# A change to a kernel

A Trainium2 kernel in raw Bass. Each change is traced through the code before it is run; then its result is given, and at the end why.

## The kernel

This version passes the check below. Parts that the changes do not touch are left out, as marked.

~~~python
import math
from contextlib import ExitStack
import numpy as np
import concourse.bass as bass
from concourse import mybir
F32 = mybir.dt.float32
BF16 = mybir.dt.bfloat16
F16 = mybir.dt.float16
I32 = mybir.dt.int32
ALU = mybir.AluOpType
ACT = mybir.ActivationFunctionType
AX = mybir.AxisListType.X
P = 128
# ... lines 14 to 16 left out
LN_EPS = 1e-05
class Sizes:
    def __init__(self, x, dst, Wk, Wa, w_time):
        self.N, self.IN = x.shape
        self.E = dst.shape[0]
        self.T, _, self.PROJ = Wk.shape
        self.TD = w_time.shape[0]
        self.OUT = Wa.shape[1] // 2
        self.H = 4
# ... lines 26 to 31 stand in the diff
        self.NBT = -(-used // (2 * self.B)) * 2
        self.NTT = self.NBT * self.B
        self.CN = self.N // P
        self.CE = self.E // P
        self.REST = self.E - self.CE * P
        self.SG = 16
        self.LN = self.SG // 2
# ... lines 39 to 49 left out
        self.KW = self.PROJ + self.TD
        self.TW = self.KW + self.DK + self.PROJ
# ... lines 52 to 62 left out
def chain(eng, sem, base=0):
    n = [0]
    def link(ins):
        n[0] += 1
        ins.then_inc(sem, 1)
        eng.wait_ge(sem, base + n[0])
    return link, n
def bc(ap, axis, count):
    shape = list(ap.shape)
    shape.insert(axis, count)
    return ap.unsqueeze(axis).broadcast_to(shape)
class Scope:
    held = []
    def __init__(self, nc, ctx, tag):
        self.nc, self.ctx, self.tag = nc, ctx, tag
    def sb(self, name, shape, dt=F32):
        return self.ctx.enter_context(self.nc.sbuf_tensor(f"{self.tag}_{name}", shape, dt))
    def pb(self, name, shape=(P, 512), dt=F32):
        return self.ctx.enter_context(self.nc.psum_tensor(f"{self.tag}_{name}", list(shape), dt))
    def sem(self, name):
        self.held.append(self.nc.alloc_semaphore(f"{self.tag}_{name}"))
        return self.held[-1]
    @classmethod
    def retire(cls, nc):
        nc.clear_and_free_semaphores(cls.held)
        cls.held = []
        nc.all_engine_barrier()
def constants(nc, k, S):
    with ExitStack() as ctx:
        s = Scope(nc, ctx, "const")
        ramp_i = s.sb("ramp_i", [P, P], I32)
        s_pool = s.sem("pool")
        s_dve = s.sem("dve")
        block = ctx.enter_context(nc.Block())
        @block.gpsimd
        def _(pool):
            link, _ = chain(pool, s_pool)
            link(nc.gpsimd.memset(k.ident[:], 0.0))
            link(nc.gpsimd.affine_select(out=k.ident[:], in_=k.ident[:], compare_op=ALU.not_equal, fill=1.0,
                                         base=0, pattern=[[-1, P]], channel_multiplier=1))
            link(nc.gpsimd.iota(ramp_i[:], pattern=[[1, P]], base=0, channel_multiplier=0))
            link(nc.gpsimd.memset(k.ones[:], 1.0))
            link(nc.gpsimd.affine_select(out=k.below[:], in_=k.ones[:], compare_op=ALU.is_gt, fill=0.0,
                                         base=0, pattern=[[1, P]], channel_multiplier=-1))
        @block.vector
        def _(dve):
            link, _ = chain(dve, s_dve)
            dve.wait_ge(s_pool, 3)
# ... lines 111 to 117 stand in the diff
    parts = [(t, min(t + per, T)) for t in range(0, T, per)]
    with ExitStack() as ctx:
        s = Scope(nc, ctx, "group")
        ty = s.sb("ty", [P, NO], I32)
        ids = s.sb("ids", [P, NO], I32)
        none = s.sb("none", [P, NTT], I32)
        one = s.sb("one", [P, T, NO])
# ... lines 125 to 127 left out
        st = s.sb("st", [P, 6, T])
# ... lines 129 to 137 left out
        s_ids, s_ty, s_none, s_in, s_n, s_dve, s_one, s_sum, s_addr, s_scat, s_out = [
            s.sem(n) for n in ("ids", "ty", "none", "in", "n", "dve", "one", "sum", "addr", "scat", "out")]
        block = ctx.enter_context(nc.Block())
        NIN = 16 * ((CN > 0) + (RN > 0))
        @block.sync
        def _(sp):
            sp.wait_ge(s_ty, 1)
            if CN:
                sp.dma_start(ty[:, 0:CN], ntype[0:CN * P].rearrange("(p c) -> p c", p=P)).then_inc(s_in, 16)
            if RN:
                sp.dma_start(ty[0:RN, CN:CN + 1], ntype[CN * P:N].unsqueeze(1)).then_inc(s_in, 16)
            sp.wait_ge(s_none, 1)
            sp.dma_start(slots.rearrange("(p c) o -> p (c o)", p=P), none[:]).then_inc(s_n, 16)
# ... lines 151 to 156 stand in the diff
            if CN:
                nc.gpsimd.iota(ids[:, 0:CN], pattern=[[1, CN]], base=0, channel_multiplier=CN).then_inc(s_ids, 1)
            if RN:
                nc.gpsimd.iota(ids[:, CN:NO], pattern=[[0, 1]], base=CN * P, channel_multiplier=1).then_inc(s_ids, 1)
            pool.wait_ge(s_n, 16)
            pool.wait_ge(s_addr, 1)
            pool.wait_ge(s_ids, (CN > 0) + (RN > 0))
            for c in range(NO):
                nc.gpsimd.indirect_dma_start(slots, bass.IndirectOffsetOnAxis(addr[:, c:c + 1], 0), ids[:, c:c + 1], None,
                                             bounds_check=last_slot, oob_is_err=False).then_inc(s_scat, 16)
            pool.wait_ge(s_scat, 16 * NO)
        @block.tensor
        def _(pe):
            pe.wait_ge(s_one, 1)
            for n, (a, b) in enumerate(parts):
                w = (b - a) * NO
                x = one[:, a:b, :].rearrange("p t c -> p (t c)")
                nc.tensor.matmul(pB[n][:, 0:w], k.below[:], x, start=True, stop=True)
                last = nc.tensor.matmul(pC[n][:, 0:w], k.ones[:], x, start=True, stop=True)
            last.then_inc(s_sum, 1)
        @block.vector
        def _(dve):
            link, _ = chain(dve, s_dve)
            nc.vector.memset(ty[:], T).then_inc(s_ty, 1)
            nc.vector.memset(none[:], N).then_inc(s_none, 1)
# ... lines 182 to 184 left out
            nc.vector.tensor_tensor(one[:], bc(ty[:], 1, T), bc(k.ramp[:, 0:T], 2, NO), ALU.is_equal).then_inc(s_one, 1)
# ... lines 186 to 189 left out
            flat = "p t c -> p (t c)"
# ... lines 191 to 217 left out
def tile_types(nc, k, S, eng, n):
    _, types = nc.values_load_multi_w_load_instructions(
        k.ttype[0:1, bass.ds(n * S.B, S.B)], engines=[eng.engine], min_val=0, max_val=S.T - 1,
        skip_runtime_bounds_check_because="a tile's type")
    return types
def in_turns(eng, count, body):
    if count > 2:
        with eng.Fori(0, count // 2 - 1) as i:
            body(2 * i, 0, i, True)
# ... lines 227 to 266 stand in the diff
            def gather_x(n, h):
                pool.wait_ge(s_idx, n + 1)
                pool.sem_inc(s_turn, 1)
                for j in range(B):
                    nc.gpsimd.indirect_dma_start(xr[h][:, j, :], None, x, bass.IndirectOffsetOnAxis(idx[h][:, j:j + 1], 0),
                                                 bounds_check=last_node, oob_is_err=False).then_inc(s_g[h], 16)
            def body(n, h, turn, more):
                if more:
                    gather_x(n + 1, 1 - h)
                pool.wait_ge(s_kv, n + 1)
                pool.sem_inc(s_turn, 1)
                for j in range(B):
                    nc.gpsimd.indirect_dma_start(table, bass.IndirectOffsetOnAxis(idx[h][:, j:j + 1], 0), kv[h][:, j, :], None,
                                                 bounds_check=last_node, oob_is_err=False).then_inc(s_sc[h], 16)
            nc.gpsimd.memset(xr[1][:], 0.0)
            nc.gpsimd.memset(xr[0][:], 0.0).then_inc(s_clr, 1)
            pool.wait_ge(s_clr, 1)
# ... lines 284 to 286 left out
        def _(dve):
            link, _ = chain(dve, s_dve)
            dve.wait_ge(s_w, 16 * (3 * KC + 3))
# ... lines 290 to 299 left out
            nc.vector.memset(W[:, :, :, PROJ:QO], 0.0).then_inc(s_wq, 1)
        @block.tensor
        def _(pe):
            pe.wait_ge(s_wq, 1)
            def body(n, h, turn, more):
                types = tile_types(nc, k, S, nc.tensor, n)
                pe.wait_ge(s_g[h], 16 * B * (turn + 1))
                pe.wait_ge(s_xTc, 2 * n)
                for j in range(B):
                    for c in range(KC):
                        last = nc.tensor.transpose(pT[j // 2][:, j % 2, c * P:(c + 1) * P], xr[h][:, j, c * P:(c + 1) * P], k.ident[:])
                    if j % 2:
                        last.then_inc(s_xT, 1)
                pe.wait_ge(s_kv, n)
                for j in range(B):
                    if j % 2 == 0:
                        pe.wait_ge(s_xTc, 2 * n + j // 2 + 1)
# ... lines 317 to 320 left out
                    nc.tensor.matmul(pP[j][:, 0:WN], k.ones[0:1, :], bias[:].rearrange("p t n -> p (t n)")[:, bass.ds(types[j] * WN, WN)],
                                     start=False, stop=True).then_inc(s_p, 1)
            in_turns(pe, NBT, body)
        @block.scalar
        def _(act):
            def stage(n, h, turn):
                act.wait_ge(s_sc[h], 16 * B * turn)
                nc.scalar.activation(idx[h][:], k.nodes[:, bass.ds(n * B, B)], ACT.Copy).then_inc(s_idx, 1)
            def body(n, h, turn, more):
# ... lines 330 to 345 left out
        last = nc.vector.tensor_tensor(oh_hi[:, par, d], bc(piece[:, d, 1, bass.ds(col, S.SG)], 1, S.NO), ramp_hi[:], ALU.is_equal)
    return last
def sort_edges(nc, k, S, src, dst, edge_attr, recs, otile1, bys):
    CT, SG, NO = S.CT, S.SG, S.NO
# ... lines 350 to 365 left out
def count_owners(nc, k, S, src, dst, edge_attr, recs, otile1, own, piece, inval, ln, ramp_hi, oh_lo, oh_hi, tri, sel, block4, base):
    CT, CE, REST, SG, NO, NT, NPC = S.CT, S.CE, S.REST, S.SG, S.NO, S.NT, S.NPC
    NG = CT // SG
    LN = S.LN
    TC = -(-NT // 4)
    assert TC <= 512
    with ExitStack() as ctx:
# ... lines 373 to 379 left out
        st = s.sb("st", [P, 5, NO])
# ... lines 381 to 395 left out
        s_in, s_ea, s_dve, s_c, s_oh, s_h, s_hc, s_o, s_oc, s_ot, s_rec, s_pad, s_prep = [
            s.sem(n) for n in ("in", "ea", "dve", "c", "oh", "h", "hc", "o", "oc", "ot", "rec", "pad", "prep")]
        block = ctx.enter_context(nc.Block())
# ... lines 399 to 418 left out
        def _(act):
            act.wait_ge(s_ea, 32 if REST else 16)
            nc.scalar.activation(ln[:], ea[:, :, 0:3], ACT.Ln, bias=1.0)
# ... lines 422 to 526 left out
def place_edges(nc, k, S, recs, bys, own, piece, inval, ln, ramp_hi, oh_lo, oh_hi, tri, sel, block4, base):
    CT, SG, NO, NT, REC, LN = S.CT, S.SG, S.NO, S.NT, S.REC, S.LN
# ... lines 529 to 532 left out
    with ExitStack() as ctx:
# ... lines 534 to 550 left out
        pT = s.pb("pT", [P, LN, P], BF16)
# ... lines 552 to 554 left out
        s_stage, s_oh, s_rowp, s_rows, s_tps, s_tlo, s_l, s_selr, s_addr, s_link, s_turn, s_rec, s_whole = [
            s.sem(n) for n in ("stage", "oh", "rowp", "rows", "tps", "tlo", "l", "selr", "addr", "link", "turn", "rec", "whole")]
        s_b, s_eq, s_cnt, s_cur, s_low = [[s.sem(f"{n}{d}") for d in range(2)] for n in ("b", "eq", "cnt", "cur", "low")]
# ... lines 558 to 561 left out
        block = ctx.enter_context(nc.Block())
        @block.scalar
        def _(act):
            def stage(g, par):
                nc.scalar.activation(own_g[:, par], own[:, :, bass.ds(g * SG, SG)], ACT.Copy)
                nc.scalar.activation(piece_g[:, par, 0:4 * SG].rearrange("p (d a t) -> p d a t", d=2, a=2), piece[:, :, :, bass.ds(g * SG, SG)], ACT.Copy).then_inc(s_stage, 1)
# ... lines 568 to 580 left out
            def body(g, par, i, more):
# ... lines 582 to 603 left out
            def transposes(g, par, u):
                pe.wait_ge(s_oh, g + 1)
                pe.wait_ge(s_tlo, U * g + u)
                for t in range(LN):
                    last = nc.tensor.transpose(pT[:, t, :], oh_lo[:, par, u % 2, :, u // 2 * LN + t], k.ident_b[:])
                last.then_inc(s_tps, 1)
# ... lines 610 to 714 left out
            def body(g, par, i, more):
                pool.wait_ge(s_rec, g + 1)
                pool.wait_ge(s_addr, g + 2)
                pool.sem_inc(s_turn, 1)
                for t in range(SG):
                    nc.gpsimd.indirect_dma_start(recs, bass.IndirectOffsetOnAxis(addr[:, par, 0, t:t + 1], 0),
                                                 rec[:, par, t, :], None, bounds_check=last_slot,
                                                 oob_is_err=False).then_inc(s_scat[par], 16)
                pad(pad_at[:, par, :], s_scat[par])
# ... lines 724 to 727 left out
def angle_table(nc, k, S, s, w_time, b_time, blk):
    G, TD, REC = S.G, S.TD, S.REC
    F3 = 3 * TD
    wb = s.sb("wb", [1, 2 * TD])
    bq = s.sb("bq", [1, F3])
    s_w, s_dve, s_blk = s.sem("w"), s.sem("dve"), s.sem("blk")
    block = s.ctx.enter_context(nc.Block())
# ... lines 735 to 746 left out
    def _(dve):
        link, _ = chain(dve, s_dve)
        link(nc.vector.memset(blk[:], 0.0))
        dve.wait_ge(s_w, 32)
        link(nc.vector.tensor_scalar(wb[:, 0:2 * TD], wb[:, 0:2 * TD], 1.0 / (2 * math.pi), None, ALU.mult))
        nc.vector.tensor_scalar(bq[:].rearrange("p (a b) -> p a b", a=3), bc(wb[:, TD:2 * TD], 1, 3), 0.25, None, ALU.add).then_inc(s_blk, 1)
# ... lines 753 to 756 left out
def exchange(nc, k, S, w_time, b_time, table, recs, spill, mid, runs, bys):
    NT, G, DK, PROJ, TD, H, NO, N, RC, REC = S.NT, S.G, S.DK, S.PROJ, S.TD, S.H, S.NO, S.N, S.RC, S.REC
# ... lines 759 to 766 left out
    RW = TD + S.TW + TD
    RQ = TD + S.KW
    R = 3
    PER = 12
# ... lines 771 to 779 left out
        row = [s.sb(f"row{n}", [P, G, RW]) for n in range(R)]
        kc = [s.sb(f"kc{n}", [P, G, KE]) for n in range(2)]
        pb = [s.sb(f"pb{n}", [P, G, RC]) for n in range(R)]
        rec = [s.sb(f"rec{n}", [P, G, REC]) for n in range(4)]
        at = [s.sb(f"at{n}", [P, G, H + 1]) for n in range(2)]
        of = [s.sb(f"of{n}", [P, G], I32) for n in range(R)]
# ... lines 786 to 791 left out
        pG = [s.pb(f"pG{n}") for n in range(3)]
# ... lines 793 to 796 left out
        (s_tab, s_oh, s_ot, s_otc, s_gat, s_ev, s_own, s_att, s_dve, s_sco, s_clr, s_turn, s_lob, s_of, s_lt, s_ltc, s_sin, s_sinv, s_q) = [
            s.sem(n) for n in ("tab", "oh", "ot", "otc", "gat", "ev", "own", "att", "dve", "sco", "clr", "turn", "lob", "of",
                               "lt", "ltc", "sin", "sinv", "q")]
        s_u, s_tu, s_fr, s_as = [[s.sem(f"{n}{h}") for h in range(2)] for n in ("u", "tu", "fr", "as")]
        s_row, s_v, s_mid, s_fwd = [[s.sem(f"{n}{h}") for h in range(R)] for n in ("row", "v", "mid", "fwd")]
        s_rec = [s.sem(f"rec{h}") for h in range(4)]
        block = ctx.enter_context(nc.Block())
# ... lines 804 to 845 left out
            def gathers(n, i, j):
                q = ring(j, R)
                pool.wait_ge(s_of, n + 1)
                pool.wait_ge(s_v[q], 16 * turn_of(i, j, R, PER))
                pool.sem_inc(s_turn, 1)
                for t in range(G):
                    nc.gpsimd.indirect_dma_start(row[q][:, t, TD:TD + S.TW], None, table,
                                                 bass.IndirectOffsetOnAxis(of[q][:, t:t + 1], 0),
                                                 bounds_check=last_node, oob_is_err=False).then_inc(s_row[q], 16)
# ... lines 855 to 1042 left out
def softmax(nc, k, S, d, att_d, keys, alpha_d, mid=None, bys=None):
# ... lines 1044 to 1046 left out
    with ExitStack() as ctx:
# ... lines 1048 to 1062 left out
        s_in, s_a, s_dve, s_sub, s_exp, s_c, s_t, s_e, s_f, s_k, s_x = [
            s.sem(n) for n in ("in", "a", "dve", "sub", "exp", "c", "t", "e", "f", "k", "x")]
        if bys is not None:
            s_turn = s.sem("turn")
            pb = [s.sb(f"pb{n}", [P, S.LATER, S.RC]) for n in range(8)]
            s_pb, s_sc = [[s.sem(f"{n}{j}") for j in range(8)] for n in ("pb", "sc")]
        block = ctx.enter_context(nc.Block())
# ... lines 1070 to 1072 left out
        def _(sp):
            kv = keys.rearrange("t e -> (t e)")
# ... lines 1075 to 1117 left out
        def _(act):
            if bys is not None:
                for n in range(S.AHEAD):
                    if n >= 8:
                        act.wait_ge(s_sc[n % 8], 16 * S.LATER * (n // 8))
                    nc.scalar.dma_start(pb[n % 8][:], mid[:, n * S.G + S.NOW:(n + 1) * S.G, :]).then_inc(s_pb[n % 8], 16)
            for h in range(H):
                act.wait_ge(s_sub, h + 1)
                nc.scalar.activation(a[:, h, :], a[:, h, :], ACT.Exp, scale=SCALE).then_inc(s_exp, 1)
# ... lines 1127 to 1167 left out
def to_runs(nc, k, S, s, d, crd, keys, att_d, load=None):
    NT, H, NB = S.NT, S.H, S.NB
# ... lines 1170 to 1177 left out
    s_r, s_dve, s_sp, s_key, s_t, s_c, s_kt, s_kc, s_o = [s.sem(n) for n in ("r", "dve", "sp", "key", "t", "c", "kt", "kc", "o")]
    block = s.ctx.enter_context(nc.Block())
# ... lines 1180 to 1205 left out
        link, _ = chain(dve, s_dve)
# ... lines 1207 to 1227 left out
    def _(act):
        for n, bs in enumerate(keyed):
            act.wait_ge(s_kt, n + 1)
            for j, b in enumerate(bs):
                last = nc.scalar.activation(keyT[0:width(b), b, :], pK[n % 2][0:width(b), j, :], ACT.Copy)
            last.then_inc(s_kc, 1)
        for n, bs in enumerate(loads):
            act.wait_ge(s_t, n + 1)
            nc.scalar.activation(attT[:, bs[0]:bs[0] + len(bs), :], pA[n % 2][:, 0:len(bs), :], ACT.Copy).then_inc(s_c, 1)
def weights(nc, k, S, d, alpha_d, al, tiles=None, of=None):
    NB, H = S.NB, S.H
    with ExitStack() as ctx2:
        s2 = Scope(nc, ctx2, f"al{d}")
        alT = s2.sb("alT", [P, NB, P])
        s_i, s_t, s_c, s_o = s2.sem("i"), s2.sem("t"), s2.sem("c"), s2.sem("o")
        pA = [s2.pb(f"pA{n}", [P, 4, P]) for n in range(2)]
        block = ctx2.enter_context(nc.Block())
        loads = [list(range(b, min(b + 4, NB))) for b in range(0, NB, 4)]
        @block.sync
        def _(sp):
            sp.dma_start(alT[:], alpha_d.rearrange("(b t) h e -> (t h) b e", t=32)).then_inc(s_i, 16)
            if tiles is not None:
                sp.dma_start(tiles[:], of).then_inc(s_o, 16)
                sp.wait_ge(s_o, 16)
        @block.tensor
        def _(pe):
            pe.wait_ge(s_i, 16)
            for n, bs in enumerate(loads):
                if n >= 2:
                    pe.wait_ge(s_c, n - 1)
                for j, b in enumerate(bs):
                    last = nc.tensor.transpose(pA[n % 2][:, j, :], alT[:, b, :], k.ident[:])
                last.then_inc(s_t, 1)
        @block.scalar
        def _(act):
            for n, bs in enumerate(loads):
                act.wait_ge(s_t, n + 1)
                nc.scalar.activation(al[:, bs[0] * 32:(bs[-1] + 1) * 32, :].rearrange("p t h -> p (t h)"),
                                     pA[n % 2][:, 0:len(bs), :].rearrange("p b e -> p (b e)"), ACT.Copy).then_inc(s_c, 1)
def aggregate(nc, k, S, s2, d, rows_v, head, al, total, crd=None, mid=None, bys=None):
    NT, G, DK, H, VW, NO = S.NT, S.G, S.DK, S.H, S.VW, S.NO
    NS = NT // G
    AW = VW + H
    HG = G // 2
    row = [s2.sb(f"row{n}", [P, G, AW]) for n in range(4)]
# ... lines 1273 to 1278 left out
    s_w, s_p, s_add, s_oh, s_neg, s_off, s_den, s_al, s_x = [s2.sem(n) for n in ("w", "p", "add", "oh", "neg", "off", "den", "al", "x")]
    block = s2.ctx.enter_context(nc.Block())
# ... lines 1281 to 1283 left out
    if bys is not None:
        pb = [s2.sb(f"pb{n}", [P, S.LATER, S.RC]) for n in range(4)]
        s_pb, s_sc = [[s2.sem(f"{n}{j}") for j in range(4)] for n in ("pb", "sc")]
        s_turn = s2.sem("turn")
# ... lines 1288 to 1300 left out
    def _(pool):
        if bys is not None:
            last_slot = nc.gpsimd.to_reg(P * S.NT - 1)
            with pool.Fori(0, (NS - SKIP) // 4) as i:
                for j in range(4):
                    pool.wait_ge(s_pb[j], 16 * (i + 1))
                    pool.sem_inc(s_turn, 1)
                    for t in range(S.LATER):
                        forward(nc, S, pb[j], t, bys, last_slot).then_inc(s_sc[j], 16)
# ... lines 1310 to 1330 left out
    def _(pe):
        def step(n, j, i, left):
# ... lines 1333 to 1336 left out
            for t in range(G):
# ... lines 1338 to 1341 left out
                if t % 2:
                    last.then_inc(s_p, 1)
        rounds(pe, step)
    @block.scalar
    def _(act):
        def scores_back():
            if bys is not None:
                v = bys.rearrange("(p c) f -> p c f", p=P)
                for j in range(4):
                    act.wait_ge(s_sc[j], 16 * S.LATER * ((NS - SKIP) // 4))
                for a in range(0, NT, NT // 8):
                    nc.scalar.dma_start(crd[:, a:a + NT // 8, :], v[:, a:a + NT // 8, S.SC:S.SC + H + 1]).then_inc(s_x, 16)
        def step(n, j, i, left):
            h = j % 2
            nc.scalar.activation(neg[h][:], k.lo[:, bass.ds(n * G, G)], ACT.Copy, scale=-1.0).then_inc(s_neg, 1)
            nc.scalar.activation(row[j][:, :, VW:AW], al[:, bass.ds(n * G, G), :], ACT.Copy).then_inc(s_al, 1)
# ... lines 1358 to 1362 left out
            act.wait_ge(s_p, n * HG)
            nc.scalar.activation(oh[h][:], off[:], ACT.Relu, bias=1.0, scale=-1.0).then_inc(s_oh, 1)
        rounds(act, step, scores_back)
        if bys is not None:
            act.wait_ge(s_x, 16 * 8)
    @block.vector
    def _(dve):
        nc.vector.memset(den[:], 0.0).then_inc(s_p, HG)
        nc.vector.memset(total[:], 0.0).then_inc(s_add, 2 * HG)
        def weigh(n, j, i):
            dve.wait_ge(s_v[j], 16 * (i + 1))
            r = row[j][:, :, head:head + H * DK].rearrange("p t (h f) -> p t h f", h=H)
            nc.vector.tensor_tensor(r, r, bc(al[:, bass.ds(n * G, G), :], 3, DK), ALU.mult).then_inc(s_w, 1)
        def add(n, j):
# ... lines 1377 to 1379 left out
            for q in range(HG):
                dve.wait_ge(s_p, (n + 1) * HG + q + 1)
# ... lines 1382 to 1391 left out
        link, _ = chain(dve, s_den)
        sums = total[:].rearrange("p (o f) -> p o f", f=AW)
        link(nc.vector.tensor_scalar(den[:], sums[:, :, VW:AW], 1e-16, None, ALU.add))
        link(nc.vector.reciprocal(den[:], den[:]))
        for h in range(H):
            part = sums[:, :, head + h * DK:head + (h + 1) * DK]
            last = nc.vector.tensor_tensor(part, part, bc(den[:, :, h], 2, DK), ALU.mult)
        if d:
            link(last)
            e0 = 0 if head else H * DK
# ... lines 1402 to 1581 stand in the diff
    mid = nc.dram_tensor("mid", [P, S.NT, S.RC], F32, kind="Internal").ap()
    bys = nc.dram_tensor("bys", [P * S.NT, S.RC], F32, kind="Internal").ap()
    runs = nc.dram_tensor("runs", [P, S.NT, S.H + 1], F32, kind="Internal").ap()
    otile1 = nc.dram_tensor("otile1", [1, S.NT], I32, kind="Internal").ap()
    keys = [nc.dram_tensor(f"keys{d}", [S.NT2, P], F32, kind="Internal").ap() for d in range(2)]
    att = [nc.dram_tensor(f"att{d}", [S.NT2, S.H, P], F32, kind="Internal").ap() for d in range(2)]
    alpha = [nc.dram_tensor(f"alpha{d}", [S.NT2, S.H, P], F32, kind="Internal").ap() for d in range(2)]
    with ExitStack() as ctx:
        s = Scope(nc, ctx, "kept")
        k = Kept()
        k.ident = s.sb("ident", [P, P])
        k.ident_b = s.sb("ident_b", [P, P], BF16)
        k.ramp = s.sb("ramp", [P, P])
        k.ones = s.sb("ones", [P, P])
        k.below = s.sb("below", [P, P])
        k.nodes = s.sb("nodes", [P, S.NTT], I32)
# ... lines 1598 to 1605 stand in the diff
            k.otile = [s2.sb("otile0", [1, S.NT], I32)]
            sort_edges(nc, k, S, src, dst, edge_attr_5, recs, otile1, bys)
            Scope.retire(nc)
            exchange(nc, k, S, w_time, b_time, table, recs, spill, mid, runs, bys)
            Scope.retire(nc)
            AW = S.VW + S.H
# ... lines 1612 to 1619 left out
            k.acc0 = s2.sb("acc0", [P, S.NO * AW])
# ... lines 1621 to 1631 left out
            Scope.retire(nc)
            with ExitStack() as ctx3:
                acc1 = Scope(nc, ctx3, "acc1").sb("acc1", [P, S.NO * AW])
                with ExitStack() as ctx4:
                    al = Scope(nc, ctx4, "agg1").sb("al", [P, S.NT2, S.H])
                    k.otile.append(Scope(nc, ctx4, "agg1").sb("otile1", [1, S.NT], I32))
# ... lines 1638 to 1647 stand in the diff
    import concourse.bacc as bacc
    from concourse.bass_utils import run_bass_kernel_spmd
    nc = bacc.Bacc("TRN2", target_bir_lowering=False, num_devices=1)
    arrays, args = {}, []
    for name in _INS:
        a = np.ascontiguousarray(inputs[name])
# ... lines 1654 to 1659 left out
~~~

## The check

Each version is built for the chip and then run in the instruction-level simulator with its race detector on. The run must end, and the outputs must be finite and agree with the reference within bounds. A version can fail by a data race, a semaphore race, a deadlock, NaN or inf, wrong values, a read of memory that it has not written, or a refusal by the build. The simulator fills memory that was never written with NaN and refuses most reads of bytes that still belong to an earlier tile. The race detector takes semaphore waits and drains, with what follows from them, as order. Queue order serves between TensorE's matmuls and transposes, except in the row-tile case below; on another engine it does not order a compute instruction's write after an earlier compute instruction's read, whatever the distance. It also counts as data races, when nothing orders them, two engines on one PSUM bank and 32-partition quadrant, reads included; two matmuls from different row tiles of one tiling mode into one bank and quadrant; and two Pool instructions in which different Q7 cores both read or both write the same 16 partitions, the cores being counted from each operand's start partition. A wait on an engine's compute instruction covers its earlier compute instructions. Most reads of SBUF or PSUM bytes last written under another tensor's name are refused, padding included.

## Change 1, to the kernel above

~~~diff
--- before.py
+++ after.py
@@ -26,6 +26,7 @@
         self.B = 4
         self.DK = (self.PROJ + self.TD) // self.H
         self.KC = self.IN // P
+        self.OC = self.OUT // P
         self.NO = -(-self.N // P)
         self.LAST = self.N - (self.NO - 1) * P
         used = (self.N + self.T * (P - 1)) // P
@@ -111,7 +112,17 @@
             link(nc.vector.tensor_copy(k.ident_b[:], k.ident[:]))
             link(nc.vector.tensor_copy(k.ramp[:], ramp_i[:]))
             link(nc.vector.tensor_copy(k.ramp16[:], bc(k.ramp[:], 2, 16)))
-def group_nodes(nc, k, S, ntype, slots):
+def projection_weights(nc, k, S, w, Wk, bk, Wq, bq, Wv, bv):
+    KO = S.KW + S.DK
+    for c in range(S.KC):
+        r = slice(c * P, (c + 1) * P)
+        nc.scalar.dma_start(w.Wqr[:, c, :, :], Wq[:, r, :].rearrange("t p n -> p t n")).then_inc(w.s_w, 16)
+        nc.scalar.dma_start(w.W[:, c, :, 0:S.PROJ], Wv[:, r, :].rearrange("t p n -> p t n")).then_inc(w.s_w, 16)
+        nc.scalar.dma_start(w.W[:, c, :, KO:S.TW], Wk[:, r, :].rearrange("t p n -> p t n")).then_inc(w.s_w, 16)
+    nc.scalar.dma_start(w.bias[:, :, 0:S.PROJ], bv.unsqueeze(0)).then_inc(w.s_w, 16)
+    nc.scalar.dma_start(w.bias[:, :, KO:S.TW], bk.unsqueeze(0)).then_inc(w.s_w, 16)
+    nc.scalar.dma_start(w.bqr[:], bq.unsqueeze(0)).then_inc(w.s_w, 16)
+def group_nodes(nc, k, S, ntype, slots, w, *params):
     T, NO, CN, NTT, N = S.T, S.NO, S.CN, S.NTT, S.N
     RN = N - CN * P
     per = 512 // NO
@@ -151,6 +162,9 @@
             sp.wait_ge(s_scat, 16 * NO)
             sp.dma_start(k.nodes[:], slots.rearrange("(p c) o -> p (c o)", p=P)).then_inc(s_out, 16)
             sp.wait_ge(s_out, 16)
+        @block.scalar
+        def _(act):
+            projection_weights(nc, k, S, w, *params)
         @block.gpsimd
         def _(pool):
             last_slot = nc.gpsimd.to_reg(P * NTT - 1)
@@ -227,40 +241,31 @@
             body(2 * i + 1, 1, i, True)
     body(count - 2, 0, count // 2 - 1, True)
     body(count - 1, 1, count // 2 - 1, False)
-def project(nc, k, S, x, Wk, bk, Wq, bq, Wv, bv, table):
+def project(nc, k, S, x, w, table, joint):
     H, DK, PROJ, T, KC, B, NBT, N, IN = S.H, S.DK, S.PROJ, S.T, S.KC, S.B, S.NBT, S.N, S.IN
     TAIL = PROJ - (H - 1) * DK
     WN, QO = S.TW, S.KW
     KO = QO + DK
     with ExitStack() as ctx:
         s = Scope(nc, ctx, "proj")
-        W = s.sb("W", [P, KC, T, WN])
-        Wqr = s.sb("Wqr", [P, KC, T, PROJ])
-        bias = s.sb("bias", [1, T, WN])
-        bqr = s.sb("bqr", [1, T, PROJ])
+        W, Wqr, bias, bqr, s_w = w.W, w.Wqr, w.bias, w.bqr, w.s_w
         idx = [s.sb(f"idx{h}", [P, B], I32) for h in range(2)]
         xr = [s.sb(f"xr{h}", [P, B, IN]) for h in range(2)]
         xT = s.sb("xT", [P, B, IN])
         kv = [s.sb(f"kv{h}", [P, B, WN]) for h in range(2)]
         pT = [s.pb(f"pT{n}", [P, 2, IN]) for n in range(2)]
         pP = [s.pb(f"pP{n}") for n in range(B)]
-        s_w, s_wq, s_clr, s_idx, s_xT, s_xTc, s_p, s_kv, s_turn, s_dve = [
-            s.sem(n) for n in ("w", "wq", "clr", "idx", "xT", "xTc", "p", "kv", "turn", "dve")]
+        s_wq, s_clr, s_idx, s_xT, s_xTc, s_p, s_kv, s_turn, s_dve, s_x = [
+            s.sem(n) for n in ("wq", "clr", "idx", "xT", "xTc", "p", "kv", "turn", "dve", "x")]
         s_g = [s.sem(f"g{h}") for h in range(2)]
         s_sc = [s.sem(f"sc{h}") for h in range(2)]
         block = ctx.enter_context(nc.Block())
         @block.sync
         def _(sp):
-            for c in range(KC):
-                r = slice(c * P, (c + 1) * P)
-                sp.dma_start(Wqr[:, c, :, :], Wq[:, r, :].rearrange("t p n -> p t n")).then_inc(s_w, 16)
-                sp.dma_start(W[:, c, :, 0:PROJ], Wv[:, r, :].rearrange("t p n -> p t n")).then_inc(s_w, 16)
-                sp.dma_start(W[:, c, :, KO:WN], Wk[:, r, :].rearrange("t p n -> p t n")).then_inc(s_w, 16)
-            sp.dma_start(bias[:, :, 0:PROJ], bv.unsqueeze(0)).then_inc(s_w, 16)
-            sp.dma_start(bias[:, :, KO:WN], bk.unsqueeze(0)).then_inc(s_w, 16)
-            sp.dma_start(bqr[:], bq.unsqueeze(0)).then_inc(s_w, 16)
+            sp.dma_start(joint[:, S.OUT:], x).then_inc(s_x, 16)
             for h in range(2):
                 sp.wait_ge(s_sc[h], 16 * B * (NBT // 2))
+            sp.wait_ge(s_x, 16)
         @block.gpsimd
         def _(pool):
             last_node = nc.gpsimd.to_reg(N - 1)
@@ -1402,180 +1407,202 @@
             old = k.acc0[:].rearrange("p (o f) -> p o f", f=AW)
             for a, b, w in ((head, k.head0, H * DK), (e0, 0 if k.head0 else H * DK, VW - H * DK)):
                 nc.vector.tensor_tensor(sums[:, :, a:a + w], sums[:, :, a:a + w], old[:, :, b:b + w], ALU.add)
-def store_sums(nc, k, S, total, sums):
-    OUT, NO, N = S.OUT, S.NO, S.N
+def store_sums(nc, k, S, total, joint, W, Wa):
+    OUT, NO, N, OC = S.OUT, S.NO, S.N, S.OC
     AW = S.VW + S.H
     t = total[:].rearrange("p (o f) -> p o f", f=AW)
     with ExitStack() as ctx:
         s = Scope(nc, ctx, "sums")
-        s_o = s.sem("o")
+        W2 = s.sb("W2", [P, OC, S.T, S.IN])
+        s_o, s_w, s_wr = s.sem("o"), s.sem("w"), s.sem("wr")
         block = ctx.enter_context(nc.Block())
         @block.sync
         def _(sp):
             if NO > 1:
-                sp.dma_start(sums[0:(NO - 1) * P, :].rearrange("(o p) f -> p o f", p=P),
+                sp.dma_start(joint[0:(NO - 1) * P, 0:OUT].rearrange("(o p) f -> p o f", p=P),
                              t[:, 0:NO - 1, 0:OUT]).then_inc(s_o, 16)
-            sp.dma_start(sums[(NO - 1) * P:N, :], t[0:S.LAST, NO - 1, 0:OUT]).then_inc(s_o, 16)
+            sp.dma_start(joint[(NO - 1) * P:N, 0:OUT], t[0:S.LAST, NO - 1, 0:OUT]).then_inc(s_o, 16)
             sp.wait_ge(s_o, 32 if NO > 1 else 16)
-def output(nc, k, S, x, sums, Wa, ba, gamma, beta, out):
-    T, OUT, IN, B, NBT, N = S.T, S.OUT, S.IN, S.B, S.NBT, S.N
-    OC = OUT // P
+        @block.scalar
+        def _(act):
+            for c in range(OC):
+                nc.scalar.dma_start(W[:, c], Wa[:, c * P:(c + 1) * P, :].rearrange("t p n -> p t n")).then_inc(s_w, 16)
+                nc.scalar.dma_start(W2[:, c], Wa[:, OUT + c * P:OUT + (c + 1) * P, :].rearrange("t p n -> p t n")).then_inc(s_w, 16)
+        @block.vector
+        def _(dve):
+            dve.wait_ge(s_w, 32 * OC)
+            nc.vector.tensor_tensor(W, W, W2[:], ALU.add).then_inc(s_wr, 1)
+            dve.wait_ge(s_wr, 1)
+def output(nc, k, S, W, joint, ba, gamma, beta, out):
+    T, OUT, IN, B, NBT, N, OC = S.T, S.OUT, S.IN, S.B, S.NBT, S.N, S.OC
+    RB = 3
     with ExitStack() as ctx:
         s = Scope(nc, ctx, "out")
-        W = s.sb("W", [P, OC, T, IN])
-        W2 = s.sb("W2", [P, T, IN])
-        bias = s.sb("bias", [1, T, 3 * IN])
-        idx = [s.sb(f"idx{h}", [P, B], I32) for h in range(2)]
-        xr = [s.sb(f"xr{h}", [P, B, IN]) for h in range(2)]
-        ag = [s.sb(f"ag{h}", [P, B, OUT]) for h in range(2)]
-        z = [s.sb(f"z{h}", [P, B, IN]) for h in range(2)]
-        aT = s.sb("aT", [P, B, OUT])
+        par = s.sb("par", [P, T, 2 * IN])
+        bias = s.sb("bias", [1, T, IN])
+        row = [s.sb(f"row{n}", [P, B, OUT + IN]) for n in range(RB)]
+        aT = [s.sb(f"aT{n}", [P, B, OUT]) for n in range(2)]
         y = s.sb("y", [P, B, IN])
+        u = s.sb("u", [P, B, IN])
+        v = s.sb("v", [P, B, IN])
+        z = [s.sb(f"z{n}", [P, B, IN]) for n in range(2)]
         sq = s.sb("sq", [P, 2, B, IN])
-        st = s.sb("st", [P, 7, B])
-        pT = [s.pb(f"pT{n}", [P, 2, OUT]) for n in range(2)]
-        pP = [s.pb(f"pP{n}", [P, 2, IN]) for n in range(2)]
-        pG = [s.pb(f"pG{n}", [P, 2, IN]) for n in range(B)]
-        s_w, s_w2, s_wr, s_clr, s_idx, s_aT, s_aTc, s_p, s_y, s_gb, s_z, s_link, s_mean, s_sq, s_var, s_root, s_turn = [
-            s.sem(n) for n in ("w", "w2", "wr", "clr", "idx", "aT", "aTc", "p", "y", "gb", "z", "link", "mean", "sq", "var", "root", "turn")]
-        s_g = [s.sem(f"g{h}") for h in range(2)]
+        total = s.sb("total", [P, 2, B])
+        mean = s.sb("mean", [P, 2, B])
+        dev = s.sb("dev", [P, 2, B])
+        var = s.sb("var", [P, 2, B])
+        root = s.sb("root", [P, 2, B])
+        inv = s.sb("inv", [P, 2, B])
+        pT = [[s.pb(f"pT{h}{n}", [P, 2, OUT]) for n in range(2)] for h in range(2)]
+        pP = [[s.pb(f"pP{h}{n}", [P, 2, IN]) for n in range(2)] for h in range(2)]
+        s_par, s_b, s_clr, s_aT, s_aTc, s_p, s_y, s_z, s_link, s_m1, s_m2, s_q1, s_q2, s_var, s_root, s_turn = [
+            s.sem(n) for n in ("par", "b", "clr", "aT", "aTc", "p", "y", "z", "link", "m1", "m2", "q1", "q2", "var", "root", "turn")]
+        s_g = [s.sem(f"g{n}") for n in range(RB)]
         s_sc = [s.sem(f"sc{h}") for h in range(2)]
         block = ctx.enter_context(nc.Block())
         @block.sync
         def _(sp):
-            for c in range(OC):
-                sp.dma_start(W[:, c], Wa[:, c * P:(c + 1) * P, :].rearrange("t p n -> p t n")).then_inc(s_w, 16)
-            for j, b in enumerate((ba, gamma, beta)):
-                sp.dma_start(bias[:, :, j * IN:(j + 1) * IN], b.unsqueeze(0)).then_inc(s_w, 16)
-            for c in range(OC):
-                if c:
-                    sp.wait_ge(s_wr, c)
-                sp.dma_start(W2[:], Wa[:, OUT + c * P:OUT + (c + 1) * P, :].rearrange("t p n -> p t n")).then_inc(s_w2, 16)
+            sp.dma_start(bias[:], ba.unsqueeze(0)).then_inc(s_b, 16)
+            for j, of in enumerate((gamma, beta)):
+                sp.dma_start(par[:, :, j * IN:(j + 1) * IN], bc(of, 0, P)).then_inc(s_par, 16)
             for h in range(2):
-                sp.wait_ge(s_sc[h], 16 * B * (NBT // 2))
+                sp.wait_ge(s_sc[h], 16 * B * ((NBT + 1 - h) // 2))
         @block.gpsimd
         def _(pool):
             last_node = nc.gpsimd.to_reg(N - 1)
-            def gathers(n, h):
-                pool.wait_ge(s_idx, n + 1)
-                pool.sem_inc(s_turn, 1)
+            def gathers(n):
+                if n >= RB:
+                    pool.wait_ge(s_z, n - RB + 1)
+                    pool.sem_inc(s_turn, 1)
                 for j in range(B):
-                    for to, of in ((ag, sums), (xr, x)):
-                        nc.gpsimd.indirect_dma_start(to[h][:, j, :], None, of, bass.IndirectOffsetOnAxis(idx[h][:, j:j + 1], 0),
-                                                     bounds_check=last_node, oob_is_err=False).then_inc(s_g[h], 16)
-            def body(n, h, turn, more):
-                if more:
-                    gathers(n + 1, 1 - h)
+                    nc.gpsimd.indirect_dma_start(row[n % RB][:, j, :], None, joint,
+                                                 bass.IndirectOffsetOnAxis(k.nodes[:, n * B + j:n * B + j + 1], 0),
+                                                 bounds_check=last_node, oob_is_err=False).then_inc(s_g[n % RB], 16)
+            for r in row:
+                nc.gpsimd.memset(r[:], 0.0).then_inc(s_clr, 1)
+            pool.wait_ge(s_clr, RB)
+            pool.sem_inc(s_turn, 1)
+            gathers(0)
+            gathers(1)
+            for n in range(NBT):
+                if n + 2 < NBT:
+                    gathers(n + 2)
                 pool.wait_ge(s_z, n + 1)
                 pool.sem_inc(s_turn, 1)
                 for j in range(B):
-                    nc.gpsimd.indirect_dma_start(out, bass.IndirectOffsetOnAxis(idx[h][:, j:j + 1], 0), z[h][:, j, :], None,
-                                                 bounds_check=last_node, oob_is_err=False).then_inc(s_sc[h], 16)
-            for b in (*xr, *ag):
-                last = nc.gpsimd.memset(b[:], 0.0)
-            last.then_inc(s_clr, 1)
-            pool.wait_ge(s_clr, 1)
-            gathers(0, 0)
-            in_turns(pool, NBT, body)
+                    nc.gpsimd.indirect_dma_start(out, bass.IndirectOffsetOnAxis(k.nodes[:, n * B + j:n * B + j + 1], 0), z[n % 2][:, j, :], None,
+                                                 bounds_check=last_node, oob_is_err=False).then_inc(s_sc[n % 2], 16)
         @block.tensor
         def _(pe):
-            pe.wait_ge(s_wr, OC)
-            def body(n, h, turn, more):
-                types = tile_types(nc, k, S, nc.tensor, n)
-                pe.wait_ge(s_g[h], 32 * B * (turn + 1))
-                pe.wait_ge(s_aTc, 2 * n)
+            flat = bias[:].rearrange("p t n -> p (t n)")
+            def transposes(n):
+                h = n % 2
+                pe.wait_ge(s_g[n % RB], 16 * B * (n // RB + 1))
+                if n >= 2:
+                    pe.wait_ge(s_aTc, 2 * (n - 1))
                 for j in range(B):
                     for c in range(OC):
-                        last = nc.tensor.transpose(pT[j // 2][:, j % 2, c * P:(c + 1) * P], ag[h][:, j, c * P:(c + 1) * P], k.ident[:])
+                        last = nc.tensor.transpose(pT[h][j // 2][:, j % 2, c * P:(c + 1) * P], row[n % RB][:, j, c * P:(c + 1) * P], k.ident[:])
                     if j % 2:
                         last.then_inc(s_aT, 1)
-                flat = bias[:].rearrange("p t n -> p (t n)")
-                pe.wait_ge(s_y, n)
+            transposes(0)
+            pe.wait_ge(s_b, 16)
+            for n in range(NBT):
+                h = n % 2
+                if n + 1 < NBT:
+                    transposes(n + 1)
+                types = tile_types(nc, k, S, nc.tensor, n)
+                if n >= 2:
+                    pe.wait_ge(s_y, n - 1)
                 for j in range(B):
                     if j % 2 == 0:
                         pe.wait_ge(s_aTc, 2 * n + j // 2 + 1)
                     for c in range(OC):
-                        nc.tensor.matmul(pP[j // 2][:, j % 2, :], aT[:, j, c * P:(c + 1) * P],
-                                         W[:].rearrange("p c t n -> p c (t n)")[:, c, bass.ds(types[j] * IN, IN)],
+                        nc.tensor.matmul(pP[h][j // 2][:, j % 2, :], aT[h][:, j, c * P:(c + 1) * P],
+                                         W.rearrange("p c t n -> p c (t n)")[:, c, bass.ds(types[j] * IN, IN)],
                                          start=(c == 0), stop=False)
-                    nc.tensor.matmul(pP[j // 2][:, j % 2, :], k.ones[0:1, :], flat[:, bass.ds(types[j] * (3 * IN), IN)],
+                    nc.tensor.matmul(pP[h][j // 2][:, j % 2, :], k.ones[0:1, :], flat[:, bass.ds(types[j] * IN, IN)],
                                      start=False, stop=True).then_inc(s_p, 1)
-                pe.wait_ge(s_gb, n)
-                for j in range(B):
-                    nc.tensor.matmul(pG[j][:].rearrange("p a n -> p (a n)"), k.ones[0:1, :],
-                                     flat[:, bass.ds(types[j] * (3 * IN) + IN, 2 * IN)], start=True, stop=True).then_inc(s_p, 1)
-            in_turns(pe, NBT, body)
         @block.scalar
         def _(act):
-            def stage(n, h, turn):
-                act.wait_ge(s_sc[h], 16 * B * turn)
-                nc.scalar.activation(idx[h][:], k.nodes[:, bass.ds(n * B, B)], ACT.Copy).then_inc(s_idx, 1)
-            def body(n, h, turn, more):
-                if more:
-                    stage(n + 1, 1 - h, turn + h)
+            def turned(n):
                 for j in range(2):
                     act.wait_ge(s_aT, 2 * n + j + 1)
-                    act.wait_ge(s_p, n * 2 * B)
-                    nc.scalar.activation(aT[:, 2 * j:2 * j + 2, :], pT[j][:], ACT.Copy).then_inc(s_aTc, 1)
-                for r in range(2):
-                    act.wait_ge(s_mean, 2 * n + r + 1)
+                    if n >= 2:
+                        act.wait_ge(s_p, (n - 1) * B)
+                    nc.scalar.activation(aT[n % 2][:, 2 * j:2 * j + 2, :], pT[n % 2][j][:], ACT.Copy).then_inc(s_aTc, 1)
+            turned(0)
+            for m in range(NBT + 1):
+                if m + 1 < NBT:
+                    turned(m + 1)
+                if m:
+                    act.wait_ge(s_m2, m)
                     for j in range(B):
-                        last = nc.scalar.activation(sq[:, r, j, :], y[:, j, :], ACT.Square, bias=st[:, 1, j:j + 1],
-                                                    accum_out=st[:, 2, j:j + 1])
-                    last.then_inc(s_sq, 1)
-                    act.wait_ge(s_var, 2 * n + r + 1)
-                    nc.scalar.activation(st[:, 4, :], st[:, 3, :], ACT.Sqrt).then_inc(s_root, 1)
-            stage(0, 0, 0)
-            in_turns(act, NBT, body)
+                        last = nc.scalar.activation(sq[:, 1, j, :], v[:, j, :], ACT.Square, bias=mean[:, 1, j:j + 1],
+                                                    accum_out=dev[:, 1, j:j + 1])
+                    last.then_inc(s_q2, 1)
+                if m < NBT:
+                    act.wait_ge(s_m1, m + 1)
+                    for j in range(B):
+                        last = nc.scalar.activation(sq[:, 0, j, :], y[:, j, :], ACT.Square, bias=mean[:, 0, j:j + 1],
+                                                    accum_out=dev[:, 0, j:j + 1])
+                    last.then_inc(s_q1, 1)
+                act.wait_ge(s_var, m + 1)
+                nc.scalar.activation(root[:], var[:], ACT.Sqrt).then_inc(s_root, 1)
         @block.vector
         def _(dve):
-            dve.wait_ge(s_w, 16 * (OC + 3))
-            for c in range(OC):
-                dve.wait_ge(s_w2, 16 * (c + 1))
-                nc.vector.tensor_tensor(W[:, c], W[:, c], W2[:], ALU.add).then_inc(s_wr, 1)
-            PER = 7
-            def body(n, h, turn, more):
-                link, n_link = chain(dve, s_link, n * PER)
-                def normalise(to, r, sem):
-                    link(nc.vector.tensor_reduce(st[:, 0, :], y[:], op=ALU.add, axis=AX))
-                    nc.vector.tensor_scalar(st[:, 1, :], st[:, 0, :], -1.0 / IN, None, ALU.mult).then_inc(s_mean, 1)
-                    dve.wait_ge(s_sq, 2 * n + r + 1)
-                    nc.vector.tensor_scalar(st[:, 3, :], st[:, 2, :], 1.0 / IN, LN_EPS, ALU.mult, ALU.add).then_inc(s_var, 1)
-                    dve.wait_ge(s_root, 2 * n + r + 1)
-                    link(nc.vector.reciprocal(st[:, 5, :], st[:, 4, :]))
+            link, _ = chain(dve, s_link)
+            flat = par[:].rearrange("p t n -> p (t n)")
+            nc.vector.memset(dev[:], 0.0)
+            link(nc.vector.memset(mean[:], 0.0))
+            for m in range(NBT + 1):
+                n = m - 1
+                if n >= 0:
+                    nc.vector.tensor_scalar(mean[:, 1, :], total[:, 1, :], -1.0 / IN, None, ALU.mult).then_inc(s_m2, 1)
+                if m < NBT:
+                    types = tile_types(nc, k, S, nc.vector, m)
+                    x = row[m % RB][:, :, OUT:OUT + IN]
                     for j in range(B):
-                        last = nc.vector.tensor_scalar(to[:, j, :], y[:, j, :], st[:, 1, j:j + 1], st[:, 5, j:j + 1], ALU.add, ALU.mult)
-                    if sem is None:
-                        link(last)
-                    else:
-                        last.then_inc(sem, 1)
-                for j in range(2):
-                    dve.wait_ge(s_p, n * 2 * B + 2 * j + 2)
-                    last = nc.vector.tensor_tensor(y[:, 2 * j:2 * j + 2, :], xr[h][:, 2 * j:2 * j + 2, :], pP[j][:], ALU.add)
-                last.then_inc(s_y, 1)
-                dve.wait_ge(s_y, n + 1)
-                normalise(y, 0, None)
-                dve.wait_ge(s_p, (n + 1) * 2 * B)
-                for j in range(B):
-                    last = nc.vector.tensor_tensor(y[:, j, :], y[:, j, :], pG[j][:, 0, :], ALU.mult)
-                link(last)
-                for j in range(B):
-                    last = nc.vector.tensor_tensor(y[:, j, :], y[:, j, :], pG[j][:, 1, :], ALU.add)
-                last.then_inc(s_gb, 1)
-                dve.wait_ge(s_gb, n + 1)
-                link(nc.vector.tensor_tensor(y[:], y[:], xr[h][:], ALU.add))
-                dve.wait_ge(s_sc[h], 16 * B * turn)
-                normalise(z[h], 1, s_z)
-                dve.wait_ge(s_z, n + 1)
-                assert n_link[0] == PER, n_link
-            in_turns(dve, NBT, body)
+                        dve.wait_ge(s_p, m * B + j + 1)
+                        last = nc.vector.scalar_tensor_tensor(out=y[:, j, :], in0=x[:, j, :], scalar=1.0, in1=pP[m % 2][j // 2][:, j % 2, :],
+                                                              op0=ALU.mult, op1=ALU.add, accum_out=total[:, 0, j:j + 1])
+                    last.then_inc(s_y, 1)
+                    dve.wait_ge(s_y, m + 1)
+                    nc.vector.tensor_scalar(mean[:, 0, :], total[:, 0, :], -1.0 / IN, None, ALU.mult).then_inc(s_m1, 1)
+                    if m == 0:
+                        dve.wait_ge(s_par, 32)
+                    for j in range(B):
+                        nc.vector.tensor_tensor(x[:, j, :], x[:, j, :], flat[:, bass.ds(types[j] * (2 * IN) + IN, IN)], ALU.add)
+                    dve.wait_ge(s_m1, m + 1)
+                    for j in range(B):
+                        last = nc.vector.scalar_tensor_tensor(out=u[:, j, :], in0=y[:, j, :], scalar=mean[:, 0, j:j + 1],
+                                                              in1=flat[:, bass.ds(types[j] * (2 * IN), IN)], op0=ALU.add, op1=ALU.mult)
+                    link(last)
+                    dve.wait_ge(s_q1, m + 1)
+                if n >= 0:
+                    dve.wait_ge(s_q2, n + 1)
+                nc.vector.tensor_scalar(var[:], dev[:], 1.0 / IN, LN_EPS, ALU.mult, ALU.add).then_inc(s_var, 1)
+                dve.wait_ge(s_root, m + 1)
+                link(nc.vector.reciprocal(inv[:], root[:]))
+                if n >= 0:
+                    if n >= 2:
+                        dve.wait_ge(s_sc[n % 2], 16 * B * (n // 2))
+                    for j in range(B):
+                        last = nc.vector.tensor_scalar(z[n % 2][:, j, :], v[:, j, :], mean[:, 1, j:j + 1], inv[:, 1, j:j + 1], ALU.add, ALU.mult)
+                    last.then_inc(s_z, 1)
+                    dve.wait_ge(s_z, n + 1)
+                if m < NBT:
+                    for j in range(B):
+                        last = nc.vector.scalar_tensor_tensor(out=v[:, j, :], in0=u[:, j, :], scalar=inv[:, 0, j:j + 1], in1=x[:, j, :],
+                                                              op0=ALU.mult, op1=ALU.add, accum_out=total[:, 1, j:j + 1])
+                    link(last)
 class Kept:
     pass
 def gnn_resnorm(nc, x, src, dst, edge_attr_5, node_type_19, Wk, bk, Wq, bq, Wv, bv, Wa, ba, gamma, beta, w_time, b_time, out):
     Scope.held = []
     S = Sizes(x, dst, Wk, Wa, w_time)
     slots = nc.dram_tensor("slots", [P * S.NTT, 1], I32, kind="Internal").ap()
-    sums = nc.dram_tensor("sums", [S.N, S.OUT], F32, kind="Internal").ap()
+    joint = nc.dram_tensor("joint", [S.N, S.OUT + S.IN], F32, kind="Internal").ap()
     table = nc.dram_tensor("table", [S.N, S.TW], F32, kind="Internal").ap()
     recs = nc.dram_tensor("recs", [P * S.NT, S.REC], F32, kind="Internal").ap()
     spill = nc.dram_tensor("spill", [P, S.NT, S.VW], F32, kind="Internal").ap()
@@ -1598,8 +1625,16 @@
         k.ttype = s.sb("ttype", [1, S.NTT], I32)
         k.ramp16 = s.sb("ramp16", [P, P, S.SG], BF16)
         constants(nc, k, S)
-        group_nodes(nc, k, S, node_type_19, slots)
-        project(nc, k, S, x, Wk, bk, Wq, bq, Wv, bv, table)
+        with ExitStack() as ctx1:
+            s1 = Scope(nc, ctx1, "weights")
+            w = Kept()
+            w.W = s1.sb("W", [P, S.KC, S.T, S.TW])
+            w.Wqr = s1.sb("Wqr", [P, S.KC, S.T, S.PROJ])
+            w.bias = s1.sb("bias", [1, S.T, S.TW])
+            w.bqr = s1.sb("bqr", [1, S.T, S.PROJ])
+            w.s_w = s1.sem("w")
+            group_nodes(nc, k, S, node_type_19, slots, w, Wk, bk, Wq, bq, Wv, bv)
+            project(nc, k, S, x, w, table, joint)
         Scope.retire(nc)
         with ExitStack() as ctx2:
             s2 = Scope(nc, ctx2, "edge")
@@ -1638,10 +1673,12 @@
                     weights(nc, k, S, 1, alpha[1], al, k.otile[1], otile1)
                     with ExitStack() as ctx5:
                         aggregate(nc, k, S, Scope(nc, ctx5, "sum1"), 1, bys_v, 0, al, acc1)
-                store_sums(nc, k, S, acc1, sums)
+                Scope.retire(nc)
+                W = k.acc0[:, 0:S.OC * S.T * S.IN].rearrange("p (c t n) -> p c t n", c=S.OC, t=S.T)
+                store_sums(nc, k, S, acc1, joint, W, Wa)
             Scope.retire(nc)
-        output(nc, k, S, x, sums, Wa, ba, gamma, beta, out)
-        Scope.retire(nc)
+            output(nc, k, S, W, joint, ba, gamma, beta, out)
+            Scope.retire(nc)
 _INS = ["x", "src", "dst", "edge_attr_5", "node_type_19", "L0_gnn_Wk", "L0_gnn_bk", "L0_gnn_Wq", "L0_gnn_bq", "L0_gnn_Wv",
         "L0_gnn_bv", "L0_gnn_Wa", "L0_gnn_ba", "L0_gnn_gamma", "L0_gnn_beta", "L0_gnn_w_time", "L0_gnn_b_time"]
 def kernel(**inputs):
~~~

### Trace

1. Hunks in diff order.
   - `Sizes` gains `OC`.
   - `projection_weights` puts 3*KC+3 loads on the ACT queue inside `group_nodes`; they touch `w.W`, `w.Wqr`, `w.bias`, `w.bqr` and `w.s_w`.
   - `project` loses its own weight tensors and loads, and gains the DMA `joint[:, S.OUT:] <- x` with `s_x`.
   - `store_sums` writes `joint[:, 0:OUT]`, loads `W` (a view of `acc0`) and `W2`, and adds them.
   - `output` is rewritten: unrolled over NBT tiles, `row` ring of 3, `aT`, `pT`, `pP` and `z` in pairs, `mean`, `dev`, `var`, `root`, `inv` and `total` with two halves, normalisation 2 of tile m-1 merged with normalisation 1 of tile m.
   - `gnn_resnorm` gets the `joint` tensor, a `weights` scope, an extra `Scope.retire`, and `output` moved inside ctx2.

2. Weight loads. Does every reader still wait? Loads number 3*KC+3, each 16. `project`'s DVE keeps `dve.wait_ge(s_w, 16 * (3 * KC + 3))`, and PE waits on `s_wq`, which DVE raises later. The waited value is the full total, so no partial count can satisfy it. `w.s_w` is retired only after `project`. The tensors outlive both blocks.

3. `joint`. The x half is written in `project`, whose SP waits `s_x` 16. The sum half is written in `store_sums`, whose SP waits `s_o`. Columns 0:OUT and OUT: are disjoint, and the gathers come after both and the barrier of `retire`. The row width OUT+IN equals that of `row`.

4. `W` in `acc0`. The last reader is aggregate's `old[:, :, b:b + w]`; the added `Scope.retire(nc)` has an all-engine barrier before ACT's DMAs overwrite. DVE waits `32 * OC`, the sum of 2*OC loads. The bytes remain under the name `acc0`. Whether OC*T*IN fits in NO*AW depends on input sizes that are not printed; the total SBUF sum cannot be formed either.

5. Pool ring in `output`. Three memsets give `s_clr` 3, waited. `gathers(0)`, `(1)`, `(2)` fill slots 0, 1, 2. `gathers(3)`, at loop n=1, waits `s_z` 1: z(0) is written in DVE iteration 1, after v(0), the last reader of `row[0]`, was linked. In the middle, `gathers(n+2)` waits `s_z` n and reuses slot (n-1)%3, whose tile n-1 is finished. The last trips issue no gather. PE's wait `16 * B * (n // RB + 1)` is met only by gathers already issued on that slot. Out-of-range rows keep zeros or finite old data.

6. `pT` and `aT`. Transposes(2) waits `s_aTc` 2, both copies of tile 0. `turned(2)` waits `s_p` 4, all matmuls of tile 0. Within a tile, `pT[h][0]` is copied after two transposes while PE fills `pT[h][1]`, another tensor. ACT therefore reads a bank that PE has left.

7. Which bank does each `pP` access touch? `pP[h][n]` is `[P, 2, IN]` fp32. The removed code put 2*IN columns of one matmul into `pG[j]`, and the PSUM page allows at most 512 fp32 per matmul, so IN <= 256 and the two halves come to at most 2048 bytes. The eight tensors `pT` and `pP` then take the eight banks, and halves 0 and 1 of one `pP` lie in one bank.

8. Is a DVE read of half 0 ordered against the PE write of half 1? PE, for n=0:
   - j=0: waits `s_aTc` 1, matmuls into `pP[0][0][:, 0, :]`, the bias matmul raises `s_p` to 1.
   - j=1: no wait, because `if j % 2 == 0` guards the only one. Its matmuls write `pP[0][0][:, 1, :]`, `s_p` to 2.

   DVE, for m=0:
   - j=0: `dve.wait_ge(s_p, m * B + j + 1)` is `s_p >= 1`; `scalar_tensor_tensor` reads `pP[0][0][:, 0, :]`.

   After `s_p` is 1, PE runs the OC matmuls and the bias matmul of j=1 and DVE reads half 0. Nothing on either side waits for the other. The removed lines waited `n * 2 * B + 2 * j + 2`, that is both halves of a pair, before reading.

9. Could another edge close it? DVE's only signals to PE go through `s_y`, waited as `s_y >= n - 1` for n >= 2 before j=0, concerning tile n-2. PE's wait on ACT's `s_aTc` for j=0 and j=1 of tile 0 (`s_aTc` 1) was already satisfied before j=0. Neither orders j=1 against DVE's j=0 read. The pair repeats at j=2 and j=3 in `pP[0][1]`, and on every later tile. All 128 partitions are involved, so the quadrants are the same. The PSUM page of the Trainium skill says TensorE writing and VectorE reading one bank and quadrant at once collide even at disjoint columns. This suspicion holds.

10. DVE and ACT statistics, briefly. `dev` and `mean` are cleared before `s_m1`; at m=0 half 1 of `dev` is 0, so `var` is LN_EPS and finite. `mean[:, 1]` is rewritten after `s_q2` and `s_z` of the previous tile. `total[:, 0]` is read after the `s_y` wait, and `total[:, 1]` after `link(last)`. `var` is rewritten after `s_root`, and `inv` after its readers are linked. In-place `x += beta` follows the `s_y` wait, and v reads it after `link`. The Trainium skill does not say how `accum_out` of `scalar_tensor_tensor` folds; both uses have op1 add.

11. Deadlock. PE's transposes(n+1) precede matmuls(n). They need gather n+1, which needs `s_z` n-1, from DVE iteration n-1, which needs matmuls(n-1), already issued. ACT's `turned(m+1)` needs transposes(m+1), issued before matmuls(m). No cycle appears. SP's final counts are 16*B*(NBT/2) on each half with even NBT, as scattered.

12. Operands. `scalar_tensor_tensor` has one PSUM input. GpSimd touches no PSUM. The DVE type loads and dynamic slices stay within T*2*IN.

13. Weighing. The fault in step 8 exists on every tile whatever the timing, because no wait separates the two accesses. The open items (SBUF room, `acc0` width) are only possible failures and nothing printed points to them. The forecast is a PSUM bank conflict between the PE matmul of odd j and the DVE read of even j, in `output`.

Verdict before the run: it fails with a data race (chance of passing: 7 in 100).

### Result

The version failed with a data race.

~~~text
PsumBankConflict: PSUM bank conflict (core 0): DVE READ(out_pP00) and the earlier PE WRITE(out_pP00) both use PSUM bank 4, partitions 0-31, and nothing orders them: the earlier instruction is PE instruction #26153 and engine DVE is only synchronized with PE instructions through #26151.
Prior Instruction I-12911 :  PE Matmult out=[dt.float32@out_pP00_set+256:[[512, 128], [1, 256]]] in=[dt.float32@edge_acc0_set:R[PE_tmp_12909][[12740, 128], [1, 256]], dt.float32@out_aT0_set+384:[[1024, 128], [1, 128]]] start_tensor_calc=False stop_tensor_calc=False tile_size=(128, 128) tile_position=(0, 0) 
Current Instruction I-14808 : DVE TensorScalarPtr wait:S[out_p]>=1 out=[dt.float32@out_y_set:[[1024, 128], [1, 256]], dt.float32@out_total_set:[[8, 128], [1, 1]]] in=[dt.float32@out_row0_set+256:[[2048, 128], [1, 256]], 1, dt.float32@out_pP00_set:[[512, 128], [1, 256]]] op0=AluOpType.mult reverse0=False op1=AluOpType.add reverse1=False apply_transpose=False is_tensor_scalar_addr=False is_scalar_tensor_tensor=True is_tensor_tensor_scan=False negate_second_output=False 
~~~

## Trying a fix

Step 8 found this fault. The DVE instruction with `wait:S[out_p]>=1` reads half 0 of `out_pP00`, bank 4; PE #26153 writes at `+256`, half 1, reading `out_aT0` at 384 (j=1, c=1). DVE is synchronized only through #26151.

~~~diff
--- before.py
+++ after.py
@@ -1564,5 +1564,5 @@
                     x = row[m % RB][:, :, OUT:OUT + IN]
                     for j in range(B):
-                        dve.wait_ge(s_p, m * B + j + 1)
+                        dve.wait_ge(s_p, m * B + j // 2 * 2 + 2)
                         last = nc.vector.scalar_tensor_tensor(out=y[:, j, :], in0=x[:, j, :], scalar=1.0, in1=pP[m % 2][j // 2][:, j % 2, :],
                                                               op0=ALU.mult, op1=ALU.add, accum_out=total[:, 0, j:j + 1])
~~~

DVE now waits for 2 before j=0 and 1 and for 4 before j=2 and 3, so both halves of a bank are written before either is read. Reuse of the bank two tiles later already waits on `s_y`. PE needs nothing from DVE inside a tile, so no deadlock arises, and the count never exceeds B per tile. The space totals stay. A second fault hidden in the statistics or the ring remains possible, but their waits recount cleanly. Chance of passing: 87 in 100.

The patched version passed the check.

The run confirms the wait for the pair: no bank conflict is left in the simulator, and none that it hid shows; on a chip the patched version was not run. The patch cures the fault. It gives up only the overlap of the read of an even `j` with the matmuls of the odd `j` in the same bank, which is the conflict itself. The merged normalisations, the ring of three rows and `joint` stay.

## Why change 1 failed

The PSUM page gives the rule: a TensorE write and a VectorE read of one bank and quadrant must be ordered, even at different columns. Before the change, `2 * j + 2` made DVE wait for both halves of a pair. On a chip the fault would show wherever the accesses overlap in time: the page measures `PSUM_COLLISION`, status 1004 and mostly wrong data for the colliding reader. This kernel on a chip: not run.

The trace in hindsight. Step 8 decided it, on the shared bank found in step 7 and with step 9 excluding an ordering edge through `s_y` or `s_aTc`; these three hold. One count is off, without effect on the forecast: step 6 says `pT[h][0]` is copied after two transposes, but `s_aT` is raised after 2 * OC of them, which is four with OUT 256 (`out_aT0` has rows of 1024 elements, B is 4).

Step 4 left the width of `acc0` and the SBUF total open because sizes are not printed. The patched version keeps both unchanged and passes, which settles them for the build. Its pass also bears out, in the simulator, the sums that step 10 expects from `accum_out`.

To carry over. When a wait on matmul results is made finer, from a pair to a single item, check whether the items share a PSUM bank and quadrant. If they do, every matmul into that bank and quadrant must be ordered against the read, whichever columns it writes: the reader can wait for the last matmul of the group that fills the bank, and the next matmul into the bank for the reader.
